# A change to a kernel

A Trainium2 kernel in Tile for eight cores. Each change is traced through the code before it is run; then its result is given, and at the end why.

## The inputs

From the reference program:

~~~python
kernel_name = 'mk_sandwich_d1_jaxref_r4_087db0'
_drawn_inputs = setup_float32
def setup_float32(seed: int=0):
    np.random.seed(seed)
    _w = jnp.asarray
    def _L0_attn_setup():
        import jax, jax.numpy as jnp
        import numpy as np
        N_EMBED = 512
        N_HEAD = 16
        HEAD_DIM = N_EMBED // N_HEAD
        def _rotate(x):
            x1, x2 = jnp.split(x, 2, axis=-1)
            return jnp.concatenate((-x2, x1), axis=-1)
        key = jax.random.key(0)
        k1, k2, k3 = jax.random.split(key, 3)
        B, T = (2, 512)
        x = jax.random.normal(k1, (B, T, N_EMBED), dtype=jnp.float32)
        w_attn = jax.random.normal(k2, ((N_HEAD + 2) * HEAD_DIM, N_EMBED), dtype=jnp.float32) * 0.02
        w_out = jax.random.normal(k3, (N_EMBED, N_EMBED), dtype=jnp.float32) * 0.02
        return {'x': x, 'w_attn': w_attn, 'w_out': w_out}
    _L0_attn_in = _L0_attn_setup()
    def _L0_ffn_setup():
        import jax, jax.numpy as jnp
        import numpy as np
        key = jax.random.key(0)
        k1, k2, k3, k4 = jax.random.split(key, 4)
        B, S, D_IN, D_OUT = (4, 1024, 512, 512)
        x = jax.random.normal(k1, (B, S, D_IN), dtype=jnp.float32)
        weight = jax.random.normal(k2, (D_OUT, D_IN), dtype=jnp.float32) * 0.02
        scale_weight = jax.random.uniform(k3, (D_OUT,), dtype=jnp.float32, minval=0.5, maxval=1.5)
        bias = jax.random.normal(k4, (D_OUT,), dtype=jnp.float32) * 0.02
        return {'x': x, 'weight': weight, 'scale_weight': scale_weight, 'bias': bias}
    _L0_ffn_in = _L0_ffn_setup()
    _d = {'L0_attn_x': _L0_attn_in['x'], 'L0_attn_w_attn': _L0_attn_in['w_attn'], 'L0_attn_w_out': _L0_attn_in['w_out'], 'L0_ffn_weight': _L0_ffn_in['weight'], 'L0_ffn_scale_weight': _L0_ffn_in['scale_weight'], 'L0_ffn_bias': _L0_ffn_in['bias']}
    _x0 = _d['L0_attn_x']
    _d['L0_attn_x'] = jax.random.normal(jax.random.fold_in(jax.random.key(0), 1), (1, 2048, 512), dtype=_x0.dtype)
    del _x0
    return _d
def setup_float32(seed=0):
    import zlib
    import numpy as np
    out = dict(_drawn_inputs(seed))
    spreads = {}
    factors = {}
    for name, (base, spread) in spreads.items():
        noise = np.random.default_rng([zlib.crc32(name.encode()), seed]).standard_normal(out[name].shape)
        drawn = base * np.exp(spread * noise) if base else spread * noise
        out[name] = jnp.asarray(drawn.astype(out[name].dtype))
    for name, factor in factors.items():
        out[name] = (out[name] * factor).astype(out[name].dtype)
    return out
def setup_inputs():
    return {k: jnp.asarray(v).astype(jnp.bfloat16) for k, v in setup_float32(0).items()}
~~~

## The kernel

This version passes the check below.

~~~python
import heapq
import numpy as np
import ml_dtypes
from concourse import mybir
import concourse.bass as bass
from concourse.libnrt import PhysicalAddress, get_dma_mask_from_physical, logical_to_physical_core_id
BF = mybir.dt.bfloat16
F32 = mybir.dt.float32
ACTF = mybir.ActivationFunctionType
ALU = mybir.AluOpType
ENG = mybir.EngineType
GROUPS = [list(range(8))]
PSUM = bass.MemoryType.PSUM
EPS = 1e-5
SCALE = 32.0 ** -0.5
CHUNKS = [(0, 0, 128), (1, 0, 64), (1, 64, 32), (1, 96, 32)]
def input_shard_spec():
    return {"L0_attn_x": (None, ("core_a", "core_b", "hbm"), None)}
def _tables():
    d = 32
    pos = np.asarray(10000.0 ** ((-2.0 * np.arange(0, d, 2) - 1.0) / d), dtype=np.float32)
    ang = np.arange(2048, dtype=np.float32)[:, None] * pos[None, :]
    rot = np.concatenate((ang, ang), axis=-1)
    cos, sin = np.cos(rot), np.sin(rot)
    tab = np.stack([np.tile(cos.T, (4, 1)), np.tile(sin.T, (4, 1))])
    tab = tab.reshape(2, 128, 8, 2, 128).transpose(2, 1, 3, 0, 4).reshape(8, 128, 512)
    rm = np.zeros((128, 128), np.float32)
    for m in range(128):
        if m % 32 < 16:
            rm[m + 16, m] = -1.0
        else:
            rm[m - 16, m] = 1.0
    mats = np.concatenate([np.eye(128, dtype=np.float32), rm], axis=1)
    pair = []
    for nb in (2, 4):
        q = 128 // nb
        pair.append((np.arange(128)[:, None] % q == np.arange(128)[None, :] % q).astype(np.float32) / nb)
    return (tab.astype(ml_dtypes.bfloat16), mats.astype(ml_dtypes.bfloat16), np.concatenate(pair, axis=1))
def kernel(tc, ins, outs):
    nc = tc.nc
    x = ins["L0_attn_x"]
    wa = ins["L0_attn_w_attn"]
    wo = ins["L0_attn_w_out"]
    wf = ins["L0_ffn_weight"]
    sw = ins["L0_ffn_scale_weight"]
    bi = ins["L0_ffn_bias"]
    out = outs[0]
    tab_np, mats_np, pair_np = _tables()
    tab_d = nc.inline_tensor(tab_np, name="rope_tab")
    mats_d = nc.inline_tensor(mats_np, name="id_rot")
    pair_d = nc.inline_tensor(pair_np, name="pairs")
    with (
        tc.tile_pool(name="sb", bufs=1) as sb,
        tc.tile_pool(name="wk", bufs=2) as wk,
        tc.tile_pool(name="ps", bufs=1, space=PSUM) as ps,
    ):
        every = sb.tile([128, 8, 320], BF, name="every")
        rbs = [sb.tile([128, 8, 4 * qc], BF, name=f"rb{n}") for n, (_, _, qc) in enumerate(CHUNKS)]
        with tc.collective(
            replica_groups=GROUPS,
            shared_outs=[every[:]] + [rb[:] for rb in rbs],
            sems=1 + len(CHUNKS),
        ) as cc:
            with tc.manual_schedule(engines={ENG.PE, ENG.Activation, ENG.DVE, ENG.Pool, ENG.SP}):
                _body(tc, nc, sb, wk, ps, cc, every, rbs, x, wa, wo, wf, sw, bi, out, tab_d, mats_d, pair_d)
def _body(tc, nc, sb, wk, ps, cc, every, rbs, x, wa, wo, wf, sw, bi, out, tab_d, mats_d, pair_d):
    xr = x[0]
    mats = sb.tile([128, 256], BF, name="mats")
    ident, rotm = mats[:, 0:128], mats[:, 128:256]
    xs = [sb.tile([128, 512], BF, name=f"xs{t}") for t in range(2)]
    wkv = sb.tile([64, 512], BF, name="wkv")
    wq = [sb.tile([128, 512], BF, name=f"wq{g}") for g in range(4)]
    tab = sb.tile([128, 2, 2, 128], BF, name="tab")
    pairm = sb.tile([128, 256], F32, name="pairm")
    won = sb.tile([128, 4, 512], BF, name="won")
    wfn = sb.tile([128, 4, 512], BF, name="wfn")
    swt = sb.tile([128, 4], BF, name="swt")
    ball = sb.tile([128, 512], BF, name="ball")
    ones = sb.tile([128, 32], BF, name="ones")
    nc.vector.memset(ones[:], 1.0)
    warm = sb.tile([128, 8], F32, name="warm")
    nc.scalar.activation(warm[:], ones[:, 0:8], ACTF.Exp)
    zero = sb.tile([128, 512], BF, name="zero")
    nc.gpsimd.memset(zero[:], 0.0)
    mhalf = sb.tile([128, 1], F32, name="mhalf")
    nc.vector.memset(mhalf[:], -0.5)
    mask = sb.tile([128, 2], F32, name="mask")
    for i in range(4):
        nc.vector.memset(mask[32 * i:32 * i + 32, 0:1], 1.0 - i % 2)
        nc.vector.memset(mask[32 * i:32 * i + 32, 1:2], float(i % 2))
    kz = [sb.tile([128, 16, 128], BF, name=f"kz{pr}") for pr in range(2)]
    vs = sb.tile([128, 16, 32], BF, name="vs")
    nc.sync.dma_start(out=xs[0][:], in_=xr[0:128, :])
    nc.scalar.dma_start(out=mats[:], in_=mats_d[:, :])
    nc.sync.dma_start(out=wkv[:], in_=wa[512:576, :])
    nc.sync.dma_start(out=xs[1][:], in_=xr[128:256, :])
    for g in range(4):
        nc.sync.dma_start(out=wq[g][:], in_=wa[g * 128:(g + 1) * 128, :])
    pid = nc.gpsimd.partition_id()
    nc.gpsimd.dma_start(out=tab[:].rearrange("p a b c -> p (a b c)"), in_=tab_d[bass.ds(pid, 1)].rearrange("o p f -> (o p) f"))
    vpid = nc.vector.partition_id()
    nc.sync.dma_start(out=won[:], in_=wo.rearrange("(t p) i -> p t i", p=128))
    nc.sync.dma_start(out=wfn[:], in_=wf.rearrange("(t p) i -> p t i", p=128))
    nc.sync.dma_start(out=pairm[:], in_=pair_d[:, :])
    with nc.allow_non_contiguous_dma(reason="512 scale values, one per weight row"):
        nc.sync.dma_start(out=swt[:], in_=sw.rearrange("(t p) -> p t", p=128))
    nc.sync.dma_start(out=ball[:], in_=bi.rearrange("(o f) -> o f", o=1).to_broadcast([128, 512]))
    xes = {}
    for n, (t, qo, qc) in enumerate(CHUNKS):
        nb, W = 128 // qc, 4 * qc
        if nb == 1:
            xes[n] = xs[t]
            continue
        xe = sb.tile([128, W], BF, name=f"xe{n}")
        for cb in range(nb):
            nc.sync.dma_start(out=xe[cb * qc:(cb + 1) * qc, :], in_=xr[t * 128 + qo:t * 128 + qo + qc, cb * W:(cb + 1) * W])
        xes[n] = xe
    def misc(shape, dt, name):
        return ps.tile(shape, dt, name=name, tag="misc", bufs=2)
    def rsqrt_of(v, name):
        r = wk.tile([128, 1], F32, name=name)
        nc.gpsimd.tensor_tensor(r[:], v, mhalf[:], ALU.pow)
        return r
    wqT = sb.tile([128, 4, 4, 128], BF, name="wqT")
    wkT = sb.tile([128, 4, 4, 32], BF, name="wkT")
    wvT = sb.tile([128, 4, 32], BF, name="wvT")
    xnT = sb.tile([128, 4, 256], BF, name="xnT")
    QT = sb.tile([128, 2, 4, 128], BF, name="QT")
    mine = sb.tile([128, 320], BF, name="mine")
    def ln_tile(t):
        st = wk.tile([128, 6], F32, name="st")
        nc.vector.bn_stats(st[:], xs[t][:])
        mv = sb.tile([128, 2], F32, name=f"xmv{t}")
        nc.vector.bn_aggr(mv[:], st[:])
        ve = wk.tile([128, 1], F32, name="ve")
        nc.vector.tensor_scalar_add(ve[:], mv[:, 1:2], EPS)
        rs = rsqrt_of(ve[:], "rs")
        return mv, rs
    def xn_tile(t, mv, rs):
        xn = wk.tile([128, 512], BF, name="xn")
        nc.vector.tensor_scalar(xn[:], xs[t][:], mv[:, 0:1], rs[:, 0:1], ALU.subtract, ALU.mult)
        return xn
    def spin(m, n=512):
        w = misc([128, 512], F32, "spin")
        for _ in range(m):
            nc.tensor.matmul(w[:, 0:n], zero[:, 0:128], zero[:, 0:n], start=True, stop=True)
    def xT_tile(t, xn):
        px = misc([128, 4, 128], BF, "px")
        for c in range(4):
            nc.tensor.transpose(px[:, c, :], xn[:, c * 128:(c + 1) * 128], ident)
        nc.scalar.copy(xnT[:, 0:2, t * 128:(t + 1) * 128], px[:, 0:2])
        nc.vector.tensor_copy(xnT[:, 2:4, t * 128:(t + 1) * 128], px[:, 2:4])
    def xt(t, c):
        return xnT[:, c, t * 128:(t + 1) * 128]
    def wq_T(g, eng):
        pw = misc([128, 4, 128], BF, "pw")
        for c in range(4):
            nc.tensor.transpose(pw[:, c, :], wq[g][:, c * 128:(c + 1) * 128], ident)
        if eng:
            nc.vector.tensor_copy(wqT[:, g], pw[:])
        else:
            nc.scalar.copy(wqT[:, g], pw[:])
    def k_mm(t):
        kv = ps.tile([128, 2, 512], F32, name="kv", tag="sc", bufs=2)
        for c in range(4):
            nc.tensor.matmul(kv[:, 0, 0:128], wkT[:, c].rearrange("p r d -> p (r d)"), xt(t, c), start=c == 0, stop=c == 3)
        return kv
    def v_mm(t, kv):
        for c in range(4):
            nc.tensor.matmul(kv[:, 1, 0:32], xt(t, c), wvT[:, c], start=c == 0, stop=c == 3)
    def k_copy(kv):
        ka = wk.tile([128, 128], BF, name="ka")
        nc.scalar.copy(ka[:], kv[:, 0, 0:128])
        return ka
    def k_rot(t, kv, ka):
        nc.tensor.matmul(kv[:, 0, 256:384], rotm, ka[:], start=True, stop=True)
        nc.scalar.copy(mine[:, 256 + t * 32:288 + t * 32], kv[:, 1, 0:32])
        cos, sin = tab[:, t, 0, :], tab[:, t, 1, :]
        k1 = wk.tile([128, 128], BF, name="k1")
        k2 = wk.tile([128, 128], BF, name="k2")
        nc.vector.tensor_tensor(k1[:], ka[:], cos, ALU.mult)
        nc.vector.tensor_tensor(k2[:], kv[:, 0, 256:384], sin, ALU.mult)
        nc.vector.tensor_tensor(mine[:, t * 128:(t + 1) * 128], k1[:], k2[:], ALU.add)
    def q_mm(t, qp, gs):
        for g in gs:
            for c in range(4):
                nc.tensor.matmul(qp[:, g * 128:(g + 1) * 128], wqT[:, g, c, :], xt(t, c), start=c == 0, stop=c == 3)
    def q_copy(t, qp, on_act):
        qa = wk.tile([128, 4, 128], BF, name="qa")
        if on_act:
            nc.scalar.copy(qa[:], qp.rearrange("p (g q) -> p g q", g=4))
        else:
            nc.vector.tensor_copy(qa[:], qp.rearrange("p (g q) -> p g q", g=4))
        return qa
    def q_rot(t, qr, qa):
        nc.tensor.matmul(qr, rotm, qa[:].rearrange("p g q -> p (g q)"), start=True, stop=True)
        q1 = wk.tile([128, 4, 128], BF, name="q1")
        q2 = wk.tile([128, 4, 128], BF, name="q2")
        cb = tab[:, t, 0, :].unsqueeze(1).to_broadcast([128, 4, 128])
        sbc = tab[:, t, 1, :].unsqueeze(1).to_broadcast([128, 4, 128])
        nc.vector.tensor_tensor(q1[:], qa[:], cb, ALU.mult)
        nc.vector.tensor_tensor(q2[:], qr.rearrange("p (g q) -> p g q", g=4), sbc, ALU.mult)
        nc.vector.tensor_tensor(QT[:, t], q1[:], q2[:], ALU.add)
    spin(6)
    l0 = ln_tile(0)
    pk = misc([128, 4, 64], BF, "pk")
    for c in range(4):
        nc.tensor.transpose(pk[:, c, :], wkv[:, c * 128:(c + 1) * 128], ident[0:64, 0:64])
    for rep in range(4):
        nc.scalar.copy(wkT[:, :, rep, :], pk[:, :, 0:32])
    nc.scalar.copy(wvT[:], pk[:, :, 32:64])
    wq_T(0, 0)
    xn0 = xn_tile(0, *l0)
    l1 = ln_tile(1)
    xT_tile(0, xn0)
    wq_T(1, 0)
    kv0 = k_mm(0)
    v_mm(0, kv0)
    ka0 = k_copy(kv0)
    xn1 = xn_tile(1, *l1)
    xT_tile(1, xn1)
    qp0 = ps.tile([128, 2, 512], F32, name="qp", tag="acc", bufs=1)
    q_mm(0, qp0[:, 0], (0,))
    k_rot(0, kv0, ka0)
    kv1 = k_mm(1)
    v_mm(1, kv1)
    ka1 = k_copy(kv1)
    wq_T(2, 1)
    q_mm(0, qp0[:, 0], (1,))
    k_rot(1, kv1, ka1)
    inc = cc.remote_dma_broadcast_einops(every[:], mine[:], remote_sem=cc.sems[0], repeat="R p f -> S p R f")
    cc.wait_inc(cc.sems[0], inc, acquire=[every[:]])
    wq_T(3, 0)
    q_mm(0, qp0[:, 0], (2, 3))
    qa0 = q_copy(0, qp0[:, 0], True)
    q_rot(0, qp0[:, 1], qa0)
    def q_tile1():
        qp = misc([128, 512], F32, "qp1")
        for g in range(4):
            q_mm(1, qp[:], (g,))
            if g % 2:
                yield 1
        qa = q_copy(1, qp[:], False)
        yield 2
        qr = misc([128, 512], F32, "qr1")
        q_rot(1, qr[:], qa)
    def kT(kb, pr, ii):
        return kz[pr][64 * ii:64 * ii + 64, kb, :]
    def vv(kb):
        return vs[:, kb, :]
    def spread(j, src):
        kk = src[:, 0:256].rearrange("p (b k) -> p b k", b=2)
        for pr in range(2):
            nc.vector.tensor_scalar(kz[pr][:, 2 * j:2 * j + 2, :], kk, mask[:, pr:pr + 1], None, ALU.mult)
        nc.vector.tensor_copy(vs[:, 2 * j:2 * j + 2, :], src[:, 256:320].rearrange("p (b d) -> p b d", b=2))
    spread(0, mine)
    def spread_rest():
        for j in range(1, 8):
            spread(j, every[:, bass.ds((vpid + j) & 7, 1), :].rearrange("p o f -> p (o f)"))
            if j > 1:
                yield 3
    woT = sb.tile([128, 4, 512], BF, name="woT")
    wfT = sb.tile([128, 4, 512], BF, name="wfT")
    bc = sb.tile([128, 512], F32, name="bc")
    preps = {}
    def prep_bias():
        st = wk.tile([128, 6], F32, name="wst")
        nc.vector.bn_stats(st[:], ball[:])
        mv = wk.tile([128, 2], F32, name="wmv")
        nc.vector.bn_aggr(mv[:], st[:])
        nc.vector.tensor_scalar(bc[:], ball[:], mv[:, 0:1], None, ALU.subtract)
        yield 1
    def prep_weights():
        for src, dst in ((won, woT), (wfn, wfT)):
            if src is wfn:
                for t in range(4):
                    nc.gpsimd.tensor_scalar(wfn[:, t], wfn[:, t], swt[:, t:t + 1], None, ALU.mult)
            for c in range(4):
                pw = misc([128, 4, 128], BF, "pw2")
                for t in range(4):
                    nc.tensor.transpose(pw[:, t, :], src[:, t, c * 128:(c + 1) * 128], ident)
                flat = pw[:].rearrange("p t o -> p (t o)")
                st = wk.tile([128, 6], F32, name="wst")
                nc.vector.bn_stats(st[:], flat)
                mv = wk.tile([128, 2], F32, name="wmv")
                nc.vector.bn_aggr(mv[:], st[:])
                nc.vector.tensor_scalar(dst[:, c], flat, mv[:, 0:1], None, ALU.subtract)
                yield 3
    def pair(nb):
        return pairm[:, (nb // 2 - 1) * 128:(nb // 2) * 128]
    def prep_group(n):
        t, qo, qc = CHUNKS[n]
        nb, W = 128 // qc, 4 * qc
        xc0 = sb.tile([128, W], F32, name=f"xc0_{n}")
        if nb == 1:
            mean = l0[0] if t == 0 else l1[0]
            nc.vector.tensor_scalar(xc0[:], xes[n][:], mean[:, 0:1], None, ALU.subtract)
            preps[n] = xc0, mean, bc
            return
        mean = sb.tile([128, 1], F32, name=f"mean{n}")
        bl = sb.tile([128, W], F32, name=f"bl{n}")
        for cb in range(nb):
            p = slice(cb * qc, (cb + 1) * qc)
            nc.gpsimd.tensor_copy(bl[p, :], bc[p, cb * W:(cb + 1) * W])
        st = wk.tile([128, 6], F32, name="wst")
        nc.vector.bn_stats(st[:], xes[n][:])
        mv = wk.tile([128, 2], F32, name="wmv")
        nc.vector.bn_aggr(mv[:], st[:])
        yield 2
        pm = misc([128, 1], F32, "pm")
        nc.tensor.matmul(pm[:], pair(nb), mv[:, 0:1], start=True, stop=True)
        nc.vector.tensor_copy(mean[:], pm[:])
        nc.vector.tensor_scalar(xc0[:], xes[n][:], mean[:, 0:1], None, ALU.subtract)
        preps[n] = xc0, mean, bl
    def inv_rms(v, qc, name, psum=False, tail=False):
        nb, W = 128 // qc, 4 * qc
        acc = wk.tile([128, 1], F32, name="ssq")
        if psum and not tail:
            st = wk.tile([128, 6], F32, name="est")
            nc.vector.bn_stats(st[:], v)
            mv = wk.tile([128, 2], F32, name="emv")
            nc.vector.bn_aggr(mv[:], st[:])
            nc.vector.tensor_scalar(acc[:], mv[:, 0:1], mv[:, 0:1], mv[:, 1:2], ALU.mult, ALU.add)
        elif psum:
            jk = wk.tile([128, W], F32, name="jk")
            nc.scalar.activation(jk[:], v, ACTF.Square, scale=float(W) ** -0.5, accum_out=acc[:])
        else:
            jk = wk.tile([128, W], F32, name="jk")
            nc.vector.scalar_tensor_tensor(jk[:], v, 1.0 / W, v, ALU.mult, ALU.mult, accum_out=acc[:])
        return acc, name
    def finish_rms(h, nb):
        acc, name = h
        src = acc
        if nb > 1:
            src = misc([128, 1], F32, "pm")
            nc.tensor.matmul(src[:], pair(nb), acc[:], start=True, stop=True)
        ve = wk.tile([128, 1], F32, name="eve")
        nc.vector.tensor_scalar_add(ve[:], src[:], EPS)
        return rsqrt_of(ve[:], name)
    ats = {}
    def half(c):
        return slice(256 * (c % 2), 256 * (c % 2) + 4 * CHUNKS[c][2])
    def normalize(c):
        qc = CHUNKS[c][2]
        N = 4 * qc
        ats[c] = sb.tile([128, 4, qc], BF, name=f"at{c}")
        pv, sm = pvb[:, half(c)], smb[:, half(c)]
        if N == 512:
            pe = sb.tile([128, N], F32, name="pe")
            se = sb.tile([128, N], F32, name="se")
            nc.scalar.copy(pe[:], pv)
            nc.vector.tensor_copy(se[:], sm)
            pv, sm = pe[:], se[:]
        rc = wk.tile([128, N], F32, name="rc")
        nc.vector.reciprocal(rc[:], sm)
        nc.vector.tensor_tensor(ats[c][:].rearrange("p g q -> p (g q)"), pv, rc[:], ALU.mult)
    def epilogue(n):
        t, qo, qc = CHUNKS[n]
        nb, W = 128 // qc, 4 * qc
        at = ats[n]
        xc0, mean, bl = preps[n]
        y = misc([128, W], F32, "y")
        for g in range(4):
            for cb in range(nb):
                p = slice(cb * qc, (cb + 1) * qc)
                nc.tensor.matmul(y[p, :], at[:, g, :], woT[:, g, cb * W:(cb + 1) * W], start=g == 0, stop=g == 3)
        h = inv_rms(y[:], qc, "r1", psum=True, tail=n == len(CHUNKS) - 1)
        yield 2
        r1 = finish_rms(h, nb)
        xc = wk.tile([128, W], BF, name="xc")
        nc.vector.scalar_tensor_tensor(xc[:], y[:], r1[:, 0:1], xc0[:], ALU.mult, ALU.add)
        h = inv_rms(xc[:], qc, "r2")
        yield 3
        J = W // 128
        pt = misc([128, J, 128], BF, "pxt")
        for j in range(J):
            nc.tensor.transpose(pt[:, j, :], xc[:, j * 128:(j + 1) * 128], ident)
        xcT = wk.tile([128, J, 128], BF, name="xcT")
        nc.vector.tensor_copy(xcT[:], pt[:])
        yield 1
        r2 = finish_rms(h, nb)
        x1 = wk.tile([128, W], F32, name="x1")
        nc.vector.tensor_scalar(x1[:], xc[:], mean[:, 0:1], None, ALU.add)
        z = misc([128, W], F32, "z")
        for c in range(4):
            ci, j = divmod(c, J)
            for cb in range(nb):
                p = slice(cb * qc, (cb + 1) * qc)
                nc.tensor.matmul(z[p, :], xcT[:, j, ci * qc:(ci + 1) * qc], wfT[:, c, cb * W:(cb + 1) * W], start=c == 0, stop=c == 3)
        zt = wk.tile([128, W], F32, name="zt")
        nc.vector.scalar_tensor_tensor(zt[:], z[:], r2[:, 0:1], bl[:], ALU.mult, ALU.add)
        h = inv_rms(zt[:], qc, "r3")
        yield 3
        r3 = finish_rms(h, nb)
        ot = sb.tile([128, W], BF, name=f"ot{n}")
        nc.vector.scalar_tensor_tensor(ot[:], zt[:], r3[:, 0:1], x1[:], ALU.mult, ALU.add)
        send(n, ot)
    def send(n, ot):
        t, qo, qc = CHUNKS[n]
        nb, W = 128 // qc, 4 * qc
        rb = rbs[n]
        sem = cc.sems[1 + n]
        orow = out[0].rearrange("(r q) d -> q r d", r=8)
        q0 = t * 128 + qo
        for arm in tc.SwitchCoreId([ENG.Pool, ENG.SP], n=128):
            r = arm.logical % 8
            root = logical_to_physical_core_id(arm.logical - r, arm.node_id_4)
            if r:
                pa = PhysicalAddress.from_phys(root, node_id=arm.node_id_4)
                cc.remote_dma(
                    rb[:, r, :], ot[:], remote_sem=sem, pid=pa.pnc, routing_id=pa.rid,
                    dma_engine_mask=get_dma_mask_from_physical(arm.pa.phys, root),
                )
            else:
                cc.wait_entry_barrier(synchronizes=[rb[:]])
                tot = 0
                for rr in range(1, 8):
                    src = logical_to_physical_core_id(arm.logical + rr, arm.node_id_4)
                    tot += bin(get_dma_mask_from_physical(src, root)).count("1")
                for cb in range(nb):
                    p = slice(cb * qc, (cb + 1) * qc)
                    cs = slice(cb * W, (cb + 1) * W)
                    nc.sync.dma_start(out=orow[q0:q0 + qc, 0, cs], in_=ot[p, :])
                cc.wait_inc(sem, tot, acquire=[rb[:]])
                for cb in range(nb):
                    p = slice(cb * qc, (cb + 1) * qc)
                    cs = slice(cb * W, (cb + 1) * W)
                    nc.sync.dma_start(out=orow[q0:q0 + qc, 1:8, cs], in_=rb[p, 1:8, :])
    stream = []
    for n, (t, qo, qc) in enumerate(CHUNKS):
        nk = 128 // qc
        for kg in range(16 // nk):
            for pr in range(2):
                stream.append((n, kg, pr, kg == 16 // nk - 1 and pr == 1))
    def scores(k):
        n, kg, pr, _ = stream[k]
        t, qo, qc = CHUNKS[n]
        N, nk = 4 * qc, 128 // qc
        s = ps.tile([128, 2, 512], F32, name="s", tag="sc", bufs=2)
        for kk in range(nk):
            for ii in range(2):
                nc.tensor.matmul(
                    s[:, ii, kk * N:(kk + 1) * N],
                    kT(kg * nk + kk, pr, ii),
                    QT[64 * ii:64 * ii + 64, t, :, qo:qo + qc],
                    start=True, stop=True,
                )
        return s
    def gather(n, k, pt, which):
        _, kg, pr, _ = stream[k]
        qc = CHUNKS[n][2]
        N, nk = 4 * qc, 128 // qc
        for kk in range(nk):
            for ii in range(2):
                i = pr + 2 * ii
                kb = kg * nk + kk
                acc = smb if which else pvb
                yield (acc[32 * i:32 * i + 32, half(n)], ones[:] if which else vv(kb), pt[:, ii, kk * N:(kk + 1) * N], i, kb)
    def accumulate(*lists):
        lists = [list(v) for v in lists]
        for j in range(max(len(v) for v in lists)):
            for v in lists:
                for dst, w, p, i, kb in v[j // 2 * 2:j // 2 * 2 + 2] if j % 2 == 0 else ():
                    nc.tensor.matmul(dst, w, p, start=kb == 0, stop=kb == 15, tile_position=(0, 32 * i))
    def finish(c, k):
        normalize(c)
        start_bg(k + (7 if c == 0 else 3), epilogue(c))
    heap = []
    seq = [0]
    def run_bg(k):
        while heap and heap[0][0] <= k:
            due, _, g = heapq.heappop(heap)
            d = next(g, None)
            if d is not None:
                seq[0] += 1
                heapq.heappush(heap, (max(due, k) + d, seq[0], g))
    def start_bg(k, g):
        seq[0] += 1
        heapq.heappush(heap, (k, seq[0], g))
    acc = ps.tile([128, 2, 512], F32, name="acc", tag="acc", bufs=1)
    pvb, smb = acc[:, 0], acc[:, 1]
    sr = spread_rest()
    next(sr)
    start_bg(0, sr)
    start_bg(1, q_tile1())
    start_bg(6, prep_weights())
    start_bg(8, prep_bias())
    start_bg(20, prep_group(0))
    start_bg(24, prep_group(1))
    start_bg(40, prep_group(2))
    start_bg(44, prep_group(3))
    U = len(stream)
    held = None
    sq = {0: scores(0), 1: scores(1)}
    for k in range(U):
        n, kg, pr, last = stream[k]
        s = sq.pop(k)
        pt = wk.tile([128, 2, 512], BF, name="pt", bufs=4)
        nc.scalar.activation(pt[:], s[:], ACTF.Exp, scale=SCALE)
        if k + 2 < U:
            sq[k + 2] = scores(k + 2)
        if held and held[0] != n and CHUNKS[held[0]][2] == 128:
            accumulate(gather(*held, 1))
            finish(held[0], k)
            held = None
        accumulate(gather(n, k, pt, 0), gather(*held, 1) if held else ())
        if held and held[0] != n:
            finish(held[0], k)
        held = (n, k, pt)
        run_bg(k)
    accumulate(gather(*held, 1))
    finish(held[0], U)
    while heap:
        run_bg(heap[0][0])
~~~

## The check

Each version is built for the chip and then run in the instruction-level simulator with its race detector on. The run must end, and the outputs must be finite and agree with the reference within bounds. A version can fail by a data race, a semaphore race, a deadlock, NaN or inf, wrong values, a read of memory that it has not written, or a refusal by the build. The simulator fills memory that was never written with NaN and refuses most reads of bytes that still belong to an earlier tile. Tile gives a tile its slot at its first write; tiles of one tag take their slots in the order in which the code first writes them, while other ready work may be reordered; a deadlock over slots is found when the kernel is built.

## Change 1, to the kernel above

~~~diff
--- before.py
+++ after.py
@@ -78,10 +78,10 @@
     ball = sb.tile([128, 512], BF, name="ball")
     ones = sb.tile([128, 32], BF, name="ones")
     nc.vector.memset(ones[:], 1.0)
-    warm = sb.tile([128, 8], F32, name="warm")
-    nc.scalar.activation(warm[:], ones[:, 0:8], ACTF.Exp)
     zero = sb.tile([128, 512], BF, name="zero")
-    nc.gpsimd.memset(zero[:], 0.0)
+    nc.vector.memset(zero[:], 0.0)
+    epsc = sb.tile([128, 1], F32, name="epsc")
+    nc.vector.memset(epsc[:], EPS)
     mhalf = sb.tile([128, 1], F32, name="mhalf")
     nc.vector.memset(mhalf[:], -0.5)
     mask = sb.tile([128, 2], F32, name="mask")
@@ -92,8 +92,11 @@
     vs = sb.tile([128, 16, 32], BF, name="vs")
     nc.sync.dma_start(out=xs[0][:], in_=xr[0:128, :])
     nc.scalar.dma_start(out=mats[:], in_=mats_d[:, :])
-    nc.sync.dma_start(out=wkv[:], in_=wa[512:576, :])
     nc.sync.dma_start(out=xs[1][:], in_=xr[128:256, :])
+    nc.scalar.dma_start(out=wkv[:], in_=wa[512:576, :])
+    warm = sb.tile([128, 8], F32, name="warm")
+    nc.scalar.activation(warm[:], ones[:, 0:8], ACTF.Ln)
+    nc.scalar.activation(warm[:], ones[:, 0:8], ACTF.Exp)
     for g in range(4):
         nc.sync.dma_start(out=wq[g][:], in_=wa[g * 128:(g + 1) * 128, :])
     pid = nc.gpsimd.partition_id()
@@ -121,9 +124,14 @@
         r = wk.tile([128, 1], F32, name=name)
         nc.gpsimd.tensor_tensor(r[:], v, mhalf[:], ALU.pow)
         return r
+    def act_rsqrt(v, name):
+        lg = wk.tile([128, 1], F32, name="lg")
+        nc.scalar.activation(lg[:], v, ACTF.Ln, bias=epsc[:, 0:1])
+        r = wk.tile([128, 1], F32, name=name)
+        nc.scalar.activation(r[:], lg[:], ACTF.Exp, scale=-0.5)
+        return r
     wqT = sb.tile([128, 4, 4, 128], BF, name="wqT")
-    wkT = sb.tile([128, 4, 4, 32], BF, name="wkT")
-    wvT = sb.tile([128, 4, 32], BF, name="wvT")
+    wkvT = sb.tile([128, 4, 64], BF, name="wkvT")
     xnT = sb.tile([128, 4, 256], BF, name="xnT")
     QT = sb.tile([128, 2, 4, 128], BF, name="QT")
     mine = sb.tile([128, 320], BF, name="mine")
@@ -132,9 +140,7 @@
         nc.vector.bn_stats(st[:], xs[t][:])
         mv = sb.tile([128, 2], F32, name=f"xmv{t}")
         nc.vector.bn_aggr(mv[:], st[:])
-        ve = wk.tile([128, 1], F32, name="ve")
-        nc.vector.tensor_scalar_add(ve[:], mv[:, 1:2], EPS)
-        rs = rsqrt_of(ve[:], "rs")
+        rs = act_rsqrt(mv[:, 1:2], "rs")
         return mv, rs
     def xn_tile(t, mv, rs):
         xn = wk.tile([128, 512], BF, name="xn")
@@ -152,98 +158,102 @@
         nc.vector.tensor_copy(xnT[:, 2:4, t * 128:(t + 1) * 128], px[:, 2:4])
     def xt(t, c):
         return xnT[:, c, t * 128:(t + 1) * 128]
-    def wq_T(g, eng):
-        pw = misc([128, 4, 128], BF, "pw")
+    def wq_T(g, pw, eng):
         for c in range(4):
             nc.tensor.transpose(pw[:, c, :], wq[g][:, c * 128:(c + 1) * 128], ident)
         if eng:
-            nc.vector.tensor_copy(wqT[:, g], pw[:])
+            nc.vector.tensor_copy(wqT[:, g], pw)
         else:
-            nc.scalar.copy(wqT[:, g], pw[:])
-    def k_mm(t):
-        kv = ps.tile([128, 2, 512], F32, name="kv", tag="sc", bufs=2)
+            nc.scalar.copy(wqT[:, g], pw)
+    def k_mm(t, kv):
         for c in range(4):
-            nc.tensor.matmul(kv[:, 0, 0:128], wkT[:, c].rearrange("p r d -> p (r d)"), xt(t, c), start=c == 0, stop=c == 3)
-        return kv
+            nc.tensor.matmul(kv[:, 0:128], wkvT[:, c, 0:32].unsqueeze(1).to_broadcast([128, 4, 32]), xt(t, c), start=c == 0, stop=c == 3)
     def v_mm(t, kv):
         for c in range(4):
-            nc.tensor.matmul(kv[:, 1, 0:32], xt(t, c), wvT[:, c], start=c == 0, stop=c == 3)
+            nc.tensor.matmul(kv[:, 256:288], xt(t, c), wkvT[:, c, 32:64], start=c == 0, stop=c == 3)
     def k_copy(kv):
         ka = wk.tile([128, 128], BF, name="ka")
-        nc.scalar.copy(ka[:], kv[:, 0, 0:128])
+        nc.scalar.copy(ka[:], kv[:, 0:128])
         return ka
     def k_rot(t, kv, ka):
-        nc.tensor.matmul(kv[:, 0, 256:384], rotm, ka[:], start=True, stop=True)
-        nc.scalar.copy(mine[:, 256 + t * 32:288 + t * 32], kv[:, 1, 0:32])
+        nc.tensor.matmul(kv[:, 128:256], rotm, ka[:], start=True, stop=True)
+        nc.scalar.copy(mine[:, 256 + t * 32:288 + t * 32], kv[:, 256:288])
         cos, sin = tab[:, t, 0, :], tab[:, t, 1, :]
         k1 = wk.tile([128, 128], BF, name="k1")
         k2 = wk.tile([128, 128], BF, name="k2")
         nc.vector.tensor_tensor(k1[:], ka[:], cos, ALU.mult)
-        nc.vector.tensor_tensor(k2[:], kv[:, 0, 256:384], sin, ALU.mult)
+        nc.vector.tensor_tensor(k2[:], kv[:, 128:256], sin, ALU.mult)
         nc.vector.tensor_tensor(mine[:, t * 128:(t + 1) * 128], k1[:], k2[:], ALU.add)
     def q_mm(t, qp, gs):
         for g in gs:
             for c in range(4):
                 nc.tensor.matmul(qp[:, g * 128:(g + 1) * 128], wqT[:, g, c, :], xt(t, c), start=c == 0, stop=c == 3)
-    def q_copy(t, qp, on_act):
-        qa = wk.tile([128, 4, 128], BF, name="qa")
+    def q_copy(qp, gs, on_act):
+        n = len(gs)
+        qa = wk.tile([128, n, 128], BF, name="qa")
+        src = qp[:, gs[0] * 128:(gs[-1] + 1) * 128].rearrange("p (g q) -> p g q", g=n)
         if on_act:
-            nc.scalar.copy(qa[:], qp.rearrange("p (g q) -> p g q", g=4))
+            nc.scalar.copy(qa[:], src)
         else:
-            nc.vector.tensor_copy(qa[:], qp.rearrange("p (g q) -> p g q", g=4))
+            nc.vector.tensor_copy(qa[:], src)
         return qa
-    def q_rot(t, qr, qa):
+    def q_rot(t, qr, qa, gs):
+        n = len(gs)
+        qr = qr[:, gs[0] * 128:(gs[-1] + 1) * 128]
         nc.tensor.matmul(qr, rotm, qa[:].rearrange("p g q -> p (g q)"), start=True, stop=True)
-        q1 = wk.tile([128, 4, 128], BF, name="q1")
-        q2 = wk.tile([128, 4, 128], BF, name="q2")
-        cb = tab[:, t, 0, :].unsqueeze(1).to_broadcast([128, 4, 128])
-        sbc = tab[:, t, 1, :].unsqueeze(1).to_broadcast([128, 4, 128])
+        q1 = wk.tile([128, n, 128], BF, name="q1")
+        q2 = wk.tile([128, n, 128], BF, name="q2")
+        cb = tab[:, t, 0, :].unsqueeze(1).to_broadcast([128, n, 128])
+        sbc = tab[:, t, 1, :].unsqueeze(1).to_broadcast([128, n, 128])
         nc.vector.tensor_tensor(q1[:], qa[:], cb, ALU.mult)
-        nc.vector.tensor_tensor(q2[:], qr.rearrange("p (g q) -> p g q", g=4), sbc, ALU.mult)
-        nc.vector.tensor_tensor(QT[:, t], q1[:], q2[:], ALU.add)
-    spin(6)
+        nc.vector.tensor_tensor(q2[:], qr.rearrange("p (g q) -> p g q", g=n), sbc, ALU.mult)
+        nc.vector.tensor_tensor(QT[:, t, gs[0]:gs[-1] + 1, :], q1[:], q2[:], ALU.add)
+    spin(5)
     l0 = ln_tile(0)
     pk = misc([128, 4, 64], BF, "pk")
     for c in range(4):
         nc.tensor.transpose(pk[:, c, :], wkv[:, c * 128:(c + 1) * 128], ident[0:64, 0:64])
-    for rep in range(4):
-        nc.scalar.copy(wkT[:, :, rep, :], pk[:, :, 0:32])
-    nc.scalar.copy(wvT[:], pk[:, :, 32:64])
-    wq_T(0, 0)
+    l1 = ln_tile(1)
+    nc.scalar.copy(wkvT[:], pk[:])
+    pw01 = ps.tile([128, 2, 4, 256], BF, name="pw01", tag="sc", bufs=2)
     xn0 = xn_tile(0, *l0)
-    l1 = ln_tile(1)
+    wq_T(0, pw01[:, 0, :, 0:128], 0)
     xT_tile(0, xn0)
-    wq_T(1, 0)
-    kv0 = k_mm(0)
-    v_mm(0, kv0)
-    ka0 = k_copy(kv0)
     xn1 = xn_tile(1, *l1)
+    kvp = ps.tile([128, 2, 512], F32, name="kvp", tag="sc", bufs=2)
+    k_mm(0, kvp[:, 0])
+    v_mm(0, kvp[:, 0])
     xT_tile(1, xn1)
+    ka0 = k_copy(kvp[:, 0])
+    wq_T(1, pw01[:, 1, :, 0:128], 0)
+    k_rot(0, kvp[:, 0], ka0)
+    k_mm(1, kvp[:, 1])
+    v_mm(1, kvp[:, 1])
+    ka1 = k_copy(kvp[:, 1])
     qp0 = ps.tile([128, 2, 512], F32, name="qp", tag="acc", bufs=1)
-    q_mm(0, qp0[:, 0], (0,))
-    k_rot(0, kv0, ka0)
-    kv1 = k_mm(1)
-    v_mm(1, kv1)
-    ka1 = k_copy(kv1)
-    wq_T(2, 1)
-    q_mm(0, qp0[:, 0], (1,))
-    k_rot(1, kv1, ka1)
+    q_mm(0, qp0[:, 0], (0, 1))
+    pw2 = misc([128, 4, 128], BF, "pw")
+    wq_T(2, pw2[:], 1)
+    k_rot(1, kvp[:, 1], ka1)
     inc = cc.remote_dma_broadcast_einops(every[:], mine[:], remote_sem=cc.sems[0], repeat="R p f -> S p R f")
     cc.wait_inc(cc.sems[0], inc, acquire=[every[:]])
-    wq_T(3, 0)
+    pw3 = misc([128, 4, 128], BF, "pw")
+    wq_T(3, pw3[:], 0)
+    qa0 = q_copy(qp0[:, 0], (0, 1), True)
+    q_rot(0, qp0[:, 1], qa0, (0, 1))
     q_mm(0, qp0[:, 0], (2, 3))
-    qa0 = q_copy(0, qp0[:, 0], True)
-    q_rot(0, qp0[:, 1], qa0)
+    qa0 = q_copy(qp0[:, 0], (2, 3), True)
+    q_rot(0, qp0[:, 1], qa0, (2, 3))
     def q_tile1():
         qp = misc([128, 512], F32, "qp1")
         for g in range(4):
             q_mm(1, qp[:], (g,))
             if g % 2:
                 yield 1
-        qa = q_copy(1, qp[:], False)
+        qa = q_copy(qp, (0, 1, 2, 3), False)
         yield 2
         qr = misc([128, 512], F32, "qr1")
-        q_rot(1, qr[:], qa)
+        q_rot(1, qr, qa, (0, 1, 2, 3))
     def kT(kb, pr, ii):
         return kz[pr][64 * ii:64 * ii + 64, kb, :]
     def vv(kb):
@@ -328,12 +338,14 @@
             jk = wk.tile([128, W], F32, name="jk")
             nc.vector.scalar_tensor_tensor(jk[:], v, 1.0 / W, v, ALU.mult, ALU.mult, accum_out=acc[:])
         return acc, name
-    def finish_rms(h, nb):
+    def finish_rms(h, nb, tail=False):
         acc, name = h
         src = acc
         if nb > 1:
             src = misc([128, 1], F32, "pm")
             nc.tensor.matmul(src[:], pair(nb), acc[:], start=True, stop=True)
+        if tail:
+            return act_rsqrt(src[:], name)
         ve = wk.tile([128, 1], F32, name="eve")
         nc.vector.tensor_scalar_add(ve[:], src[:], EPS)
         return rsqrt_of(ve[:], name)
@@ -352,21 +364,27 @@
             nc.vector.tensor_copy(se[:], sm)
             pv, sm = pe[:], se[:]
         rc = wk.tile([128, N], F32, name="rc")
-        nc.vector.reciprocal(rc[:], sm)
+        if c == len(CHUNKS) - 1:
+            lg = wk.tile([128, N], F32, name="lgs")
+            nc.scalar.activation(lg[:], sm, ACTF.Ln)
+            nc.scalar.activation(rc[:], lg[:], ACTF.Exp, scale=-1.0)
+        else:
+            nc.vector.reciprocal(rc[:], sm)
         nc.vector.tensor_tensor(ats[c][:].rearrange("p g q -> p (g q)"), pv, rc[:], ALU.mult)
     def epilogue(n):
         t, qo, qc = CHUNKS[n]
         nb, W = 128 // qc, 4 * qc
         at = ats[n]
+        tail = n == len(CHUNKS) - 1
         xc0, mean, bl = preps[n]
         y = misc([128, W], F32, "y")
         for g in range(4):
             for cb in range(nb):
                 p = slice(cb * qc, (cb + 1) * qc)
                 nc.tensor.matmul(y[p, :], at[:, g, :], woT[:, g, cb * W:(cb + 1) * W], start=g == 0, stop=g == 3)
-        h = inv_rms(y[:], qc, "r1", psum=True, tail=n == len(CHUNKS) - 1)
+        h = inv_rms(y[:], qc, "r1", psum=True, tail=tail)
         yield 2
-        r1 = finish_rms(h, nb)
+        r1 = finish_rms(h, nb, tail)
         xc = wk.tile([128, W], BF, name="xc")
         nc.vector.scalar_tensor_tensor(xc[:], y[:], r1[:, 0:1], xc0[:], ALU.mult, ALU.add)
         h = inv_rms(xc[:], qc, "r2")
@@ -378,7 +396,7 @@
         xcT = wk.tile([128, J, 128], BF, name="xcT")
         nc.vector.tensor_copy(xcT[:], pt[:])
         yield 1
-        r2 = finish_rms(h, nb)
+        r2 = finish_rms(h, nb, tail)
         x1 = wk.tile([128, W], F32, name="x1")
         nc.vector.tensor_scalar(x1[:], xc[:], mean[:, 0:1], None, ALU.add)
         z = misc([128, W], F32, "z")
@@ -391,7 +409,7 @@
         nc.vector.scalar_tensor_tensor(zt[:], z[:], r2[:, 0:1], bl[:], ALU.mult, ALU.add)
         h = inv_rms(zt[:], qc, "r3")
         yield 3
-        r3 = finish_rms(h, nb)
+        r3 = finish_rms(h, nb, tail)
         ot = sb.tile([128, W], BF, name=f"ot{n}")
         nc.vector.scalar_tensor_tensor(ot[:], zt[:], r3[:, 0:1], x1[:], ALU.mult, ALU.add)
         send(n, ot)
@@ -417,15 +435,10 @@
                 for rr in range(1, 8):
                     src = logical_to_physical_core_id(arm.logical + rr, arm.node_id_4)
                     tot += bin(get_dma_mask_from_physical(src, root)).count("1")
-                for cb in range(nb):
-                    p = slice(cb * qc, (cb + 1) * qc)
-                    cs = slice(cb * W, (cb + 1) * W)
-                    nc.sync.dma_start(out=orow[q0:q0 + qc, 0, cs], in_=ot[p, :])
+                ov = orow[q0:q0 + qc].rearrange("q r (cb f) -> cb q r f", cb=nb)
+                nc.sync.dma_start(out=ov[:, :, 0, :], in_=ot[:].rearrange("(cb q) f -> cb q f", cb=nb))
                 cc.wait_inc(sem, tot, acquire=[rb[:]])
-                for cb in range(nb):
-                    p = slice(cb * qc, (cb + 1) * qc)
-                    cs = slice(cb * W, (cb + 1) * W)
-                    nc.sync.dma_start(out=orow[q0:q0 + qc, 1:8, cs], in_=rb[p, 1:8, :])
+                nc.sync.dma_start(out=ov[:, :, 1:8, :], in_=rb[:, 1:8, :].rearrange("(cb q) r f -> cb q r f", cb=nb))
     stream = []
     for n, (t, qo, qc) in enumerate(CHUNKS):
         nk = 128 // qc
@@ -464,7 +477,7 @@
                     nc.tensor.matmul(dst, w, p, start=kb == 0, stop=kb == 15, tile_position=(0, 32 * i))
     def finish(c, k):
         normalize(c)
-        start_bg(k + (7 if c == 0 else 3), epilogue(c))
+        start_bg(k + {512: 7, 256: 3, 128: 2}[4 * CHUNKS[c][2]], epilogue(c))
     heap = []
     seq = [0]
     def run_bg(k):
~~~

### Trace

1. Hunks in order.
 - Setup: `warm` moves later and gains Ln; `zero` goes to Vector; `epsc` [128,1] is added.
 - Loads: `wkv` moves to the scalar queue.
 - `act_rsqrt`: Ln then Exp, new tag `lg`.
 - `wkT` and `wvT` become `wkvT` [128,4,64].
 - `ln_tile` uses `act_rsqrt`.
 - K, V and Q helpers: `pw01` and `kvp` on tag `sc`, `qp` on `acc`, Q rotated in two halves.
 - `finish_rms` gains `tail`; the last `normalize` uses Ln/Exp.
 - `send`: per-`cb` DMAs merge into one.
 - `finish`: delay 2 for width 128.

2. Setup. `zero` is written by `nc.vector.memset(zero[:], 0.0)` before `spin(5)`, so `spin` reads written bytes. `epsc` is written before its first use as bias. `warm` is written twice on one engine with no reader between, and its input `ones` is already set. `wkv` is still written whole, 64 by 512, before the `pk` transposes. No wait belonged to the old queue choice, since Tile makes the semaphores. Closed.

3. `act_rsqrt`. `nc.scalar.activation(lg[:], v, ACTF.Ln, bias=epsc[:, 0:1])` gives ln(var + 1e-5); Exp with scale -0.5 gives its inverse square root. In `ln_tile` the input is a variance near 1. In the tail `src` is a mean square in PSUM: `pm`, for nb = 4. ScalarE may read PSUM at fp32. Bias is fp32 [128,1]. The Trainium skill says the exp and ln functions share one shipped set, and the back end places loads in any case. The argument is positive, so no NaN. Closed.

4. Are two `rs` tiles alive too long? `l0` then `l1` are made before `xn_tile(0, *l0)`. Tag `rs` has bufs=2, so both fit; `xmv0` and `xmv1` are separate names. `lg` is read at once. Closed.

5. PSUM space. `pw01` is 2*4*256*2 = 4096 bytes, two banks; `kvp` is 2*512*4 = 4096. Tag `sc` holds two slots of two banks, `acc` two, `misc` two: eight in all. Order on `sc`: `pw01`, `kvp`, `s` for k=0, `s` for k=1. `pw01` is last read by the copy in `wq_T(1, ...)`, and `kvp` by `k_rot(1, ...)`; both precede `scores(0)`. No slot cycle.

6. Does `pw01[:, 0, :, 0:128]` cross a bank? Block c starts at byte 512c, length 256; the last ends at 1792, inside bank 0. `pw01[:, 1]` starts at 2048. Each transpose is unit step, even length, 4-byte aligned. The copies read [128,4,128] into `wqT[:, g]`. Closed.

7. `kvp` bits. In bank 0: K in columns 0:128, V in 256:288, rotation in 128:256. `k_mm(0)` runs c = 0..3 to its stop before `v_mm(0)` starts; `k_rot` comes last as a single matmul. A `start` clears bits, not data, so finished K and V values stay. Tile 1 uses bank 1. ScalarE copies V out of the bank that the rotation writes, but Tile serializes same-bank accesses. Closed.

8. Stationary operand: `wkvT[:, c, 0:32].unsqueeze(1).to_broadcast([128, 4, 32])`. It has 128 columns in order rep, d, as `p (r d)` had, and partitions come from dim 0. Is a zero outer step legal for the stationary load? The encoding carries step and count pairs, and the column count remains 128. The Trainium skill gives FWL a column step range that includes zero, but names no repeated-column case. The values equal the former replicated ones; a builder objection remains a small risk.

9. Q halves. `q_mm(0, ..., (0, 1))` fills columns 0:256 of `qp0[:, 0]`; `q_copy` reads them before `(2, 3)` fills 256:512. Rotations write columns 0:256 then 256:512 of `qp0[:, 1]`. The second `start` clears bits only. `QT[:, 0, 0:2]` and `[2:4]` are both written before `scores(0)`. `wqT` groups 2 and 3 are copied before use. Tags `qa`, `q1` and `q2` now hold n=2 and n=4 shapes, sized to the larger. `q_tile1` passes tiles, and `qp[:, 0:512]` slices them. Closed.

10. Last `normalize`. `sm` for chunk 3 is `smb[:, 256:384]`, a sum of 2048 exponentials, positive. exp(-ln s) is the reciprocal to fp32 table accuracy. `lgs` and `rc` are written before reading. Closed.

11. Background order. Stream lengths are 32, 16, 8, 8, U=64. `finish(1, 48)` is due at 51, then 53, 56, 57, 60. `finish(2, 56)` is now due at 58, then 60, 63, 64, 67. At 60 both are due; the lower sequence number belongs to epilogue 1, pushed at 57. `misc` thus sees y(2), pm(1), pm(2), the same sequence as with delay 3 (59, 60, 61); pm(1) frees its slot while y(2) is held. `finish(3, 64)` is due at 66: y(3), pm(2) at 67, pm(3) at 68, the same pattern. `ssq` has at most two alive: one from 57 to 60 and one from 58 to 60. `preps[2]` and `preps[3]` start at 40 and 44 and are complete. The dict keys 512, 256, 128 cover all widths. Closed.

12. `send`. Source `ot[:].rearrange("(cb q) f -> cb q f", cb=nb)`: for nb = 2, steps are 64 rows by 2, one row by 64, 1 by 256. Is this the mis-addressed form? The Trainium skill warns that a DMA's SBUF pattern whose later dim steps partitions takes the partition from dim 0 only. Taken literally, q would run along partition 0 and 64 past the row of `ot`, beginning with chunk 1; chunk 0 has cb of size 1. But this split differs from the warned `(k p) f -> p k f`: 2 times 64 rows is one uniform walk of 128 partitions, so the two dims fold back to one row step by 128 with the element order unchanged. Whether the fold is done is not in the printed lines.

13. Destination: `ov` has steps W, 512, 131072, 1, matching `orow` columns cb*W and rows q0+q; r 1:8 matches `rb[:, 1:8, :]`. Each output element is named once. The wait `cc.wait_inc(sem, tot, acquire=[rb[:]])` still stands before the `rb` read, and `tot` is unchanged.

14. Weighing. Slots, bits, ordering and numerics close. The riskiest new access is the split SBUF source in `send`, then the broadcast stationary operand. If the split is lowered unfolded, the result is a read outside `ot` or a refusal. As flat indexing both name exactly the bytes the old loops named, and the uniform 128-partition walk closes the order. The forecast is a narrow pass.

Verdict before the run: it passes the check (chance of passing: 57 in 100).

### Result

The version was refused by the build.

~~~text
AssertionError: matmul: the stationary operand (lhsT) lowers to [[256, 128], [0, 4], [1, 32]], which must be a [K, M] pattern with exactly one free dimension (got 3 dims including the partition dim); slice or rearrange lhsT so its free dims merge (the compiler back end: "RHS AP can only have one free dimension")
~~~

## Trying a fix

Step 8 of the trace raised this operand and left it as a small risk. The message's dims are `wkvT`'s 256-element row, 4 repeats at step 0, and 32 K columns. Steps 0 and 1 cannot merge into one free dimension, so for one 128-column stationary operand the four copies must exist in memory.

~~~diff
--- before.py
+++ after.py
@@ -132,5 +132,5 @@
         return r
     wqT = sb.tile([128, 4, 4, 128], BF, name="wqT")
-    wkvT = sb.tile([128, 4, 64], BF, name="wkvT")
+    wkvT = sb.tile([128, 4, 160], BF, name="wkvT")
     xnT = sb.tile([128, 4, 256], BF, name="xnT")
     QT = sb.tile([128, 2, 4, 128], BF, name="QT")
@@ -168,8 +168,8 @@
     def k_mm(t, kv):
         for c in range(4):
-            nc.tensor.matmul(kv[:, 0:128], wkvT[:, c, 0:32].unsqueeze(1).to_broadcast([128, 4, 32]), xt(t, c), start=c == 0, stop=c == 3)
+            nc.tensor.matmul(kv[:, 0:128], wkvT[:, c, 0:128], xt(t, c), start=c == 0, stop=c == 3)
     def v_mm(t, kv):
         for c in range(4):
-            nc.tensor.matmul(kv[:, 256:288], xt(t, c), wkvT[:, c, 32:64], start=c == 0, stop=c == 3)
+            nc.tensor.matmul(kv[:, 256:288], xt(t, c), wkvT[:, c, 128:160], start=c == 0, stop=c == 3)
     def k_copy(kv):
         ka = wk.tile([128, 128], BF, name="ka")
@@ -215,5 +215,7 @@
         nc.tensor.transpose(pk[:, c, :], wkv[:, c * 128:(c + 1) * 128], ident[0:64, 0:64])
     l1 = ln_tile(1)
-    nc.scalar.copy(wkvT[:], pk[:])
+    nc.scalar.copy(wkvT[:, :, 96:160], pk[:])
+    for rep in range(3):
+        nc.scalar.copy(wkvT[:, :, rep * 32:(rep + 1) * 32], pk[:, :, 0:32])
     pw01 = ps.tile([128, 2, 4, 256], BF, name="pw01", tag="sc", bufs=2)
     xn0 = xn_tile(0, *l0)
~~~

`wkvT[:, c, 0:128]` is one unit-step free dimension. The copy of `pk` fills columns 96:160 with the fourth K repeat and V, and three more copies fill 0:96, so every byte is written before use. The tile takes 1280 bytes per partition, as the two old tiles did. No other printed stationary operand has two free dimensions. The main risk is hidden behind this refusal: the split SBUF patterns in `send`. Chance of passing: 64 in 100.

The patched version was refused by the build.

~~~text
ValueError: Unable to balance aps with more than 3 dims for APs out and rb0_104 with shapes [128, 7, 1, 512] and [1, 128, 7, 512]; aps [[512, 128], [131072, 7], [1, 1], [1, 512]] and [[524288, 1], [4096, 128], [512, 7], [1, 512]]
Generated at kernel.py:443
ant_traceback:   File "test.py", line 546, in test_kernel
_ret = kernel(tc, ins, outs)
File "kernel.py", line 65, in kernel
_body(tc, nc, sb, wk, ps, cc, every, rbs, x, wa, wo, wf, sw, bi, out, tab_d, mats_d, pair_d)
File "kernel.py", line 525, in _body
run_bg(k)
File "kernel.py", line 488, in run_bg
d = next(g, None)
File "kernel.py", line 417, in epilogue
send(n, ot)
File "kernel.py", line 443, in send
nc.sync.dma_start(out=ov[:, :, 1:8, :], in_=rb[:, 1:8, :].rearrange("(cb q) r f -> cb q r f", cb=nb))
[cut]
~~~

### A second try, on top of the first

The first fault is gone: the build passes the K matmuls and now stops at the return DMA in `send`, which the refusal hid. For chunk 0, `nb` is 1. The destination lists `[[512, 128], [131072, 7], [1, 1], [1, 512]]`, with the unit dim third; the source `rb0_104` lists `[[524288, 1], [4096, 128], [512, 7], [1, 512]]`, with it first. Change 1 made both sides four-dimensional by folding the `cb` loop into one DMA, and the balancer takes at most three. For `nb` of 2 or 4 the destination steps W, 512, 131072 and 1 cannot fold either. A repair can issue one three-dimensional DMA per `cb`. The `ot` store makes the same split of SBUF partitions into two dims, the form the Trainium skill's DMA page warns mis-addresses, so it gets the same loop.

~~~diff
--- before.py
+++ after.py
@@ -439,7 +439,9 @@
                     tot += bin(get_dma_mask_from_physical(src, root)).count("1")
                 ov = orow[q0:q0 + qc].rearrange("q r (cb f) -> cb q r f", cb=nb)
-                nc.sync.dma_start(out=ov[:, :, 0, :], in_=ot[:].rearrange("(cb q) f -> cb q f", cb=nb))
+                for cb in range(nb):
+                    nc.sync.dma_start(out=ov[cb, :, 0, :], in_=ot[cb * qc:(cb + 1) * qc, :])
                 cc.wait_inc(sem, tot, acquire=[rb[:]])
-                nc.sync.dma_start(out=ov[:, :, 1:8, :], in_=rb[:, 1:8, :].rearrange("(cb q) r f -> cb q r f", cb=nb))
+                for cb in range(nb):
+                    nc.sync.dma_start(out=ov[cb, :, 1:8, :], in_=rb[cb * qc:(cb + 1) * qc, 1:8, :])
     stream = []
     for n, (t, qo, qc) in enumerate(CHUNKS):
~~~

Each return DMA now pairs `[qc, 7, W]` with `[qc, 7, W]`, three dims, and each own-row store pairs `[qc, W]` with `[qc, W]`. The steps equal those of the loops that passed, the SBUF partitions stay in dim 0, and every output element is written once. `wait_inc` still stands before the `rb` reads. What remains is a fault that both refusals hid, in slots, races or the Ln/Exp numerics, which the recount finds sound. Chance of passing: 84 in 100.

The patched version passed the check.

The run confirms that both refusals are gone, in the build and the simulator; it was not run on a chip. The patch cures both faults. It gives up the single `pk` copy and the single DMA per side, and keeps the packed tile. The split of the `ot` store was never tested alone: the build had passed that line for chunk 0, where `cb` counts 1, and stopped two statements later.

## Why change 1 failed

The message of the first refusal sets the deciding rule: a stationary operand is a `[K, M]` pattern with exactly one free dimension. Beside a step-1 run, an outer free dim of count above 1 merges only when its step equals the run's length, and a repeat at step 0 never has that. Before the change the replication was done by four ScalarE copies into `wkT`, whose slice per `c` was one contiguous run.

The second refusal sets another rule: the two sides of a DMA can be balanced only up to three dims each. The old loop over `cb` kept both patterns of each return DMA at `[qc, 7, W]`, with the SBUF partitions in dim 0. A dim of count 1 did not help, since it was still counted, so even chunk 0 was refused.

On a chip. The build refuses this version, so no program exists and nothing reaches a chip.

The trace in hindsight. Step 8 asked the right question, "Is a zero outer step legal for the stationary load?", and left it at "a builder objection remains a small risk". It counted 128 columns, where the number of free dims decided. The earlier kernel's `.rearrange("p r d -> p (r d)")` over a materialised copy was a printed sign that one flat dim was wanted. The FWL step range cited there concerns one column step, so it did not support two free dims.

Step 13 matched the elements of `ov` and `rb` one by one and never counted the dims of the two patterns; that count was the second fault. Step 12 looked at the partition split of `ot` alone. Its doubt about addressing was not run for `nb` of 2 or 4: the build stopped at chunk 0, and the patched version has no such split. Step 14 did rank `send` as the riskiest, for another reason than the one the build met.

To carry over. When a change replaces a materialised stationary operand by a broadcast view, write its step and count pairs after slicing and check that all free dims merge into one; a step-0 dim of count above 1 beside a step-1 run does not. When it folds a loop of DMAs into one, count the dims of both sides as well as their elements.
